# Quantised two-layer cross-attention, feed-forward block, then routed mixture of experts

A Trainium2 kernel in raw Bass, and a series of changes to it. Each change is traced through the code, then its result is given.

The kernel runs each engine as its own instruction stream and orders the streams only by counting semaphores. The tensor engine transposes weights, context and tokens through PSUM. It then runs `attention_steps` over 16 groups of four batches, with two attention layers offset by two steps, and afterwards the feed-forward products, the router and the expert layers. `act` evacuates operands, computes the exponentials and copies the transposed probabilities; `dve` takes maxima and sums and adds each layer's output to its input; `pool` multiplies by the inverse sums. The eight PSUM banks are reused from phase to phase, and several semaphores are seeded so that the first wait on a buffer passes. Dummy matmuls from `keep_busy` and `fill`, which carry no semaphore increment, stand where the tensor engine would otherwise idle.

## The inputs

The reference program's inputs, by name, type and shape:

~~~text
x: float32 [64, 128, 128]
ctx_768: float32 [64, 77, 96]
L0_xattn_W_d2v: float32 [128, 96]
L0_xattn_b_d2v: float32 [128]
L0_xattn_W_img: float32 [128, 128]
L0_xattn_b_img: float32 [128]
L0_xattn_W_txt: float32 [128, 128]
L0_xattn_b_txt: float32 [128]
L0_xattn_W_att0: float32 [64, 128]
L0_xattn_b_att0: float32 [64]
L0_xattn_W_att1: float32 [64, 128]
L0_xattn_b_att1: float32 [64]
L0_xattn_W_f1: float32 [512, 256]
L0_xattn_b_f1: float32 [512]
L0_xattn_W_f2: float32 [128, 512]
L0_xattn_b_f2: float32 [128]
L0_ffn_router_w: float32 [8, 128]
L0_ffn_W1: float32 [8, 128, 512]
L0_ffn_b1: float32 [8, 512]
L0_ffn_W2: float32 [8, 512, 128]
L0_ffn_b2: float32 [8, 128]
~~~

## The kernel

This version passes the check below. Parts that the changes do not touch are left out, as marked.

~~~python
from contextlib import ExitStack
import numpy as np
import concourse.bass as bass
from concourse import mybir
F32 = mybir.dt.float32
BF16 = mybir.dt.bfloat16
I32 = mybir.dt.int32
I16 = mybir.dt.int16
ALU = mybir.AluOpType
ACT = mybir.ActivationFunctionType
AX = mybir.AxisListType.X
P = 128
B = 64
S = 128
E = 128
CT = 77
DC = 96
KV = 64
FF = 512
NC = FF // P
NX = 8
T = B * S
GB = 4
G = B // GB
GT = GB * S
GC = GB * CT
CP = 112
CJ = B * CT // CP
CAP = int(np.ceil(T / NX * 1.25))
NT = T // P + NX
USED = NT - 1
RING = 12
DEPTH = 4
LAG = 10
HS = G // 2
SC = 16
NQ = CJ // 4
QC = 4 * CP
NP = 4
PC = B * CT // NP
XP = 8
OWN = (0, 3, 6)
AG = 5
GR = 4
XW = E + 2
MAGIC = 12582912.0
EPS = 1e-5
LEVELS = 7
HALF = 4 ** LEVELS
HT = 16
FAR = 32768
WIDTHS = (DC, E, E, E, E, NC * 2 * E, FF)
COUNTS = (E * DC, E * E, E * E, KV * E, KV * E, FF * 2 * E, E * FF)
D2V, IMG, TXT, ATT0, ATT1, F1, F2 = range(7)
NSMALL = 7 + NC + 3
Q_CTX, Q_VIS, Q_IMG, Q_X, Q_CAT, Q_H = range(6)
def wait(eng, sem, value):
    if not isinstance(value, int) or value > 0:
        eng.wait_ge(sem, value)
def wait_alone(eng, sem, value, passed):
    if not isinstance(value, int) or value > 0:
        eng.wait_ge(sem, value)
        eng.sem_inc(passed, 1)
def for_loop(eng, start, end, body):
    with eng.Fori(start, end) as i:
        body(i)
class Chain:
    def __init__(self, eng, sem):
        self.eng, self.sem, self.base, self.count = eng, sem, 0, 0
    def link(self, ins):
        ins.then_inc(self.sem, 1)
        self.count += 1
    def join(self):
        self.eng.wait_ge(self.sem, self.base + self.count)
# ... lines 75 to 81 left out
def xattn_moe(nc, x, ctx_in, weights, biases, router_w, W1, b1, W2, b2, out):
    rows = nc.dram_tensor("token_rows", (T, XW), F32).ap()
    with ExitStack() as stack:
        def sb(name, shape, dtype=F32):
            return stack.enter_context(nc.sbuf_tensor(name, shape, dtype))
        def sem(name):
            return stack.enter_context(nc.semaphore(name))
        psum = stack.enter_context(nc.psum_tensor("psum", [P, 8, 512], F32))
# ... lines 90 to 110 left out
        attT = sb("attT", [P, 2, 2, KV], BF16)
        f1T = sb("f1T", [P, 2, FF], BF16)
        f2T = sb("f2T", [P, NC, E], BF16)
        small_w = sb("small_w", [NX + NX * NC, E])
# ... lines 115 to 146 left out
        def take(n):
            at[0] += n
            return keys[:, at[0] - n:at[0]]
        fused0 = [take(GT) for _ in range(GR)]
        fused1 = [take(GT) for _ in range(GR)]
        kT = [[take(GC) for _ in range(GR)] for _ in range(2)]
        ktok = [[take(GB * P)[0:CT + 1, :] for _ in range(n)] for n in (2, GR)]
        qb_f = qb[:, :].bitcast(F32)
        prob = [[qb_f[:, (2 * l + n) * GC:(2 * l + n + 1) * GC].rearrange("p (b c) -> p b c", b=GB)
                 for n in range(2)] for l in range(2)]
        probT = [sb(f"probT{l}", [CT + 1, GT]) for l in range(2)]
# ... lines 158 to 167 left out
        def route(n):
            return big[:, n * 512:(n + 1) * 512]
# ... lines 170 to 174 left out
        def take_f(n):
            cut[0] += n
            return xqT_f[:, cut[0] - n:cut[0]]
# ... lines 178 to 223 left out
        s_tr = sem("transposed")
        s_trc = sem("transposed_copied")
        s_trd = sem("transposed_copied_vector")
        s_mm = sem("linear_done")
# ... lines 228 to 312 left out
        WOFF = [sum(WIDTHS[:k]) for k in range(7)]
        def wslice(t, k):
            return t[0:KV if k in (ATT0, ATT1) else P, WOFF[k]:WOFF[k] + WIDTHS[k]]
        def bank(n, width=512, rows_=P):
            return psum[0:rows_, n, 0:width]
        def bank_b(n):
            return psum[:, n, :].bitcast(BF16)
        def c4(i):
            return bass.ds(i * GC, GC)
        def g4(i):
            return bass.ds(i * GT, GT)
        def attention_steps(loop, step):
            for t in range(GR - 1):
                step(t, t, t)
            loop(1, G // GR, lambda r: [step(r * GR + (n - 1), (n - 1) % GR, G - 2) for n in range(GR)])
            for t in range(G - 1, G + 3):
                step(t, t % GR, t)
        def hidden_steps(loop, step):
            for t in range(-1, 5):
                step(t, t % 2, t)
            loop(0, (G - 6) // 2, lambda r: [step(r * 2 + (5 + n), (5 + n) % 2, G - 2) for n in range(2)])
            for t in range(G - 1, G + 4):
                step(t, t % 2, t)
# ... lines 336 to 376 left out
        def _(pool):
# ... lines 378 to 391 left out
            for m in (ident, ident_b):
                pool.affine_select(out=m[:, :], in_=m[:, :], compare_op=ALU.not_equal, fill=1.0, base=0,
                                   pattern=[[-1, P]], channel_multiplier=1).then_inc(s_const, 1)
            pool.affine_select(out=not_before_b[:, :], in_=not_before_b[:, :], compare_op=ALU.is_gt, fill=-1.0, base=0,
                               pattern=[[1, P]], channel_multiplier=-1).then_inc(s_const, 1)
            for d in range(-(P // NX) + 1, P // NX):
                pool.affine_select(out=same_expert[:, :], in_=same_expert[:, :], compare_op=ALU.not_equal, fill=1.0,
                                   base=NX * d, pattern=[[-1, P]], channel_multiplier=1).then_inc(s_cc, 1)
                pool.wait_ge(s_cc, 5 + d + P // NX)
# ... lines 401 to 412 left out
            pool.iota(tile_no[:, :], pattern=[[1, NT]], base=0, channel_multiplier=0,
                      allow_small_or_imprecise_dtypes=True).then_inc(s_const, 1)
            pool.iota(tile_no_b[:, :], pattern=[[1, NT]], base=0, channel_multiplier=0,
                      allow_small_or_imprecise_dtypes=True).then_inc(s_const, 1)
            pool.iota(row_no_b[:, :], pattern=[[1, P]], base=0, channel_multiplier=0,
                      allow_small_or_imprecise_dtypes=True).then_inc(s_const, 1)
            pool.iota(part_no[:, :], pattern=[[0, 1]], base=0, channel_multiplier=1,
                      allow_small_or_imprecise_dtypes=True).then_inc(s_const, 1)
            pool.iota(turn_no[:, :], pattern=[[1, B]], base=1, channel_multiplier=0,
                      allow_small_or_imprecise_dtypes=True).then_inc(s_const, 1)
            pool.wait_ge(s_mmc, 2 * NQ + 2)
            v = feat[:, :].rearrange("p (b a c) -> p b a c", b=B, a=CT // 11)
            so_far = qb_f[:, 4 * GC:4 * GC + B * 11].rearrange("p (b c) -> p b c", b=B)
            parts = [v[:, :, a, :] for a in range(CT // 11)] + [so_far[:, :, c] for c in range(1, 11)]
            for n, new in enumerate(parts[1:]):
# ... lines 428 to 432 left out
            def norm(l, i, n):
                pool.wait_ge(s_r[l], i + 1)
                pr = prob[l][n % 2]
                pool.tensor_tensor(pr, pr, arec[:, l, :].unsqueeze(2).to_broadcast([P, GB, CT]), ALU.mult
                                   ).then_inc(s_p[l], 1)
            def residual(i):
                xr = xall[:, bass.ds(i * GB, GB), 0:E]
                pool.tensor_tensor(xr, xr, bf2[:, :].unsqueeze(1).to_broadcast([P, GB, E]), ALU.add).then_inc(s_res, 1)
            def step(t, n, last):
                if last < G:
                    norm(0, t, n)
                if 2 <= last < G + 2:
                    norm(1, t - 2, n + 2)
                if last < G:
                    residual(t)
            pool.wait_ge(s_small, 16 * NSMALL)
# ... lines 449 to 458 left out
            def gather(a):
                n = a % RING
                wait(pool, s_prep, a - RING + 1)
                pool.indirect_dma_start(xg[n], None, rows, bass.IndirectOffsetOnAxis(ap=src_of[:, a:a + 1], axis=0)
                                        ).then_inc(s_g[n], 16)
            def scatter(a):
                n = a % RING
                pool.wait_ge(s_y, a + 1)
                pool.indirect_dma_start(out_rows, bass.IndirectOffsetOnAxis(ap=dst_of[:, a:a + 1], axis=0), y[n], None,
                                        bounds_check=T - 1, oob_is_err=False).then_inc(s_o[n], 16)
# ... lines 469 to 476 left out
        def _(act):
            def linear(src_bank, dst, k, b):
                return act.activation(dst, src_bank, ACT.Identity, bias=bcol[:, b:b + 1], scale=scale[:, k:k + 1])
# ... lines 480 to 484 left out
            def scale_up(dst, src, k, done):
                act.activation(dst, src, ACT.Identity, bias=magic[0:dst.shape[0], :],
                               scale=inv[0:dst.shape[0], k:k + 1]).then_inc(done, 1)
            act.wait_ge(s_const, 15)
            act.activation(warm[:, :], magic[0:1, :], ACT.Identity, scale=0.0)
# ... lines 490 to 497 left out
            act.copy(attT[:, :, :, :], bank_b(0)[:, 3 * P:4 * P].rearrange("p (l k) -> p l k", l=2)
                     .unsqueeze(2).to_broadcast([P, 2, 2, KV])).then_inc(s_wT, 1)
            for k in range(NQ):
                act.wait_ge(s_tr, k + 1)
                act.copy(qa[0:DC, QC * k:QC * k + QC], bank_b(3 + k % 2)[0:DC, 0:QC]).then_inc(s_trc, 1)
            def linears(first, k):
                for n in range(NQ):
                    act.wait_ge(s_mm, first + n + 1)
                    linear(bank(5 + (first + n) % 2, QC), feat[:, QC * n:QC * n + QC], k, k).then_inc(s_mmc, 1)
# ... lines 507 to 509 left out
            act.wait_ge(s_wtr, 2)
            act.copy(f1T[:, :, :], bank_b(1).rearrange("p (h f) -> p h f", h=2)).then_inc(s_wT, 1)
            act.wait_ge(s_wtr, 3)
            act.copy(f2T[:, :, :], bank_b(2)[:, 0:FF].rearrange("p (c d) -> p c d", c=NC)).then_inc(s_wT, 1)
# ... lines 514 to 518 left out
            def normalise(n):
                act.wait_ge(s_rs0, 2)
                for t in range(n * XP, (n + 1) * XP):
                    m = act.activation(xn[:, t, :], xall[:, t, 0:E], ACT.Identity, bias=tmp[:, 0, t:t + 1],
                                       scale=xall[:, t, E + 1:E + 2])
                m.then_inc(s_xn, 1)
# ... lines 525 to 529 left out
            act.wait_ge(s_sc, 2)
            linears(NQ, IMG)
            for n in range(3, AG):
                normalise(n)
# ... lines 534 to 536 left out
            def scale_tokens(k, done):
                act.wait_ge(s_inv, k + 1)
                w = T // XP
                for n in range(XP):
                    if n not in OWN:
                        scale_up(big[:, w * n:w * n + w], big[:, w * n:w * n + w], k, done)
# ... lines 543 to 545 left out
            for n in range(XP // 2):
                act.wait_ge(s_tr, NQ + n + 1)
                act.copy(xqT[:, w * n:w * n + w], bank_b(n)).then_inc(s_trc, 1)
            act.sem_inc(s_pt[0], 1)
            act.sem_inc(s_pt[1], 1)
            def operands(i, n):
                act.wait_ge(s_fmm, i + 1)
                wait(act, s_up[0], i - (GR - 2))
                linear(bank(0), fused0[n % GR], TXT, TXT).then_inc(s_f, 1)
                for l in range(2):
                    act.wait_ge(s_kmm[l], i + 1)
                    wait(act, s_smm[l], i - (GR - 1))
                    linear(bank(1 + l, GC), kT[l][n % GR], ATT0 + l, ATT0 + l).then_inc(s_k[l], 1)
            def key_tokens(i, n):
                act.wait_ge(s_kt, i + 1)
                for l in range(2):
                    wait(act, s_av[l], i - (GR - 2) if l else i)
                    v = bank(7, GB * P, CT).rearrange("p (b l k) -> p b l k", b=GB, l=2)[:, :, l:l + 1, :]
                    m = act.activation(ktok[l][n % (GR if l else 2)][0:CT, :].rearrange("p (b a k) -> p b a k", b=GB, a=2),
                                       v.to_broadcast([CT, GB, 2, KV]), ACT.Copy,
                                       scale=scale[0:CT, ATT0 + l:ATT0 + l + 1])
                m.then_inc(s_ktc, 1)
            def exp(l, i, n):
                act.wait_ge(s_sub[l], i + 2)
                pr = prob[l][n % 2]
                act.activation(pr, pr, ACT.Exp, scale=float(E) ** -0.5).then_inc(s_e[l], 1)
            def probs_out(l, i):
                act.wait_ge(s_t[l], i + 2)
                act.wait_ge(s_av[l], i + 1)
                act.copy(probT[l][0:CT, :], bank(3 + l, 512, CT)).then_inc(s_pt[l], 1)
            def step(t, n, last):
                if 1 <= last < G + 1:
                    probs_out(0, t - 1)
                if last < G:
                    exp(0, t, n)
                if 3 <= last:
                    probs_out(1, t - 3)
                if 2 <= last < G + 2:
                    exp(1, t - 2, n + 2)
                if last < G - 1:
                    operands(t + 1, n + 1)
                if last < G:
                    key_tokens(t, n)
            act.wait_ge(s_sc, 4)
# ... lines 590 to 600 left out
            def relu(h, c):
                products = hint[c // 2][:, 2 * h:2 * h + 2, c % 2, :]
                act.activation(u[h % 2][:, c, :].rearrange("p (g n) -> p g n", g=2), products, ACT.Relu,
                               bias=h_bias[:, c:c + 1], scale=h_scale[:, :]).then_inc(s_relu, 1)
            def sqrt2(k):
                act.wait_ge(s_var2, k + 1)
                act.activation(tmp[:, 3, 0:SC], tmp[:, 2, 0:SC], ACT.Sqrt).then_inc(s_std2, 1)
            def x1T_out(i):
                act.wait_ge(s_x2t, i + 1)
                wait(act, s_lt, i - 1)
                act.copy(xsT[i % 2], bank(2 + i % 2)).then_inc(s_x2c, 1)
# ... lines 612 to 628 left out
            act.wait_ge(s_d, 1)
            act.activation(route(0), route(0), ACT.Exp).then_inc(s_ex, 1)
            for i in range(B // HT):
                act.wait_ge(s_ht, i + 1)
                act.activation(hot_tile[:, i * HT:(i + 1) * HT, 0, :], hot[:, i * HT:(i + 1) * HT, :], ACT.Copy,
                               scale=part_no[:, :]).then_inc(s_hp, 1)
            def gathered_out(a, n):
                act.wait_ge(s_gt, a + 1)
                wait(act, s_l1, a - (DEPTH - 1))
                act.copy(gT[n % DEPTH], bank(n % 2, P)).then_inc(s_gc, 1)
            def hidden_out(a, n):
                act.wait_ge(s_l1, a + 1)
                wait(act, s_l2, a - (DEPTH - 1))
                for c in range(NC - 1):
                    m = act.activation(hT[n % DEPTH][:, P * c:P * c + P], bank(2 + n % 2)[:, P * c:P * c + P],
                                       ACT.Relu, bias=b1_now[n % DEPTH][:, c:c + 1])
                m.then_inc(s_hc, 1)
            gathered_out(0, 0)
            gathered_out(1, 1)
            for a in range(RING):
                gathered_out(a + 2, a + 2)
                hidden_out(a, a)
            with act.Fori(1, NT // RING - 1) as r:
                for n in range(RING):
                    gathered_out(r * RING + (n + 2), n + 2)
                    hidden_out(r * RING + n, n)
            for a in range(NT - RING, USED):
                if a + 2 < USED:
                    gathered_out(a + 2, a + 2)
                hidden_out(a, a)
        @block.tensor
        def _(pe):
            pe.sem_inc(s_trc, 2)
            pe.sem_inc(s_mmc, 2)
            def spread_max(k):
                pe.wait_ge(s_amax, k + 1)
                pe.transpose(psum[0:1, 7, 0:P], amax[:, k:k + 1], ident[:, :]).then_inc(s_grow, 1)
                pe.wait_ge(s_gm, k + 1)
                pe.matmul(psum[:, 7, P + k:P + k + 1], ones[0:1, :], gmax[0:1, k:k + 1],
                          start=True, stop=True).then_inc(s_gcol, 1)
            pe.wait_ge(s_const, 15)
            spread_max(Q_CTX)
            pe.wait_ge(s_wsum, 7)
            pe.matmul(bank(6, 7), ones[:, :], wsum[:, :], start=True, stop=True).then_inc(s_wtot, 1)
            pe.wait_ge(s_wq, 5)
            for k in (D2V, IMG, TXT):
                pe.transpose(bank_b(0)[0:WIDTHS[k], P * k:P * k + P], wslice(wq, k), ident_b[:, :])
            pe.transpose(bank_b(0)[:, 3 * P:3 * P + KV], wslice(wq, ATT0), ident_b[0:KV, 0:KV])
            pe.transpose(bank_b(0)[:, 3 * P + KV:4 * P], wslice(wq, ATT1), ident_b[0:KV, 0:KV]).then_inc(s_wtr, 1)
            cq = ctx_q.rearrange("p (j d) -> p j d", j=CJ)
            for k in range(NQ):
                pe.wait_ge(s_trc, k + 1)
                pe.wait_ge(s_cq, (4 * k + 3) * NP // CJ + 1)
                for j in range(4):
                    m = pe.transpose(bank_b(3 + k % 2)[0:DC, CP * j:CP * j + CP], cq[:, 4 * k + j, :],
                                     ident_b[0:CP, 0:CP])
                m.then_inc(s_tr, 1)
            pe.wait_ge(s_wq, 7)
            f1q = wslice(wq, F1).rearrange("p (c h i) -> p c h i", c=NC, h=2)
            for c in range(NC):
                for h in range(2):
                    m = pe.transpose(bank_b(1)[:, h * FF + c * P:h * FF + c * P + P], f1q[:, c, h, :], ident_b[:, :])
            m.then_inc(s_wtr, 1)
            f2q = wslice(wq, F2).rearrange("p (c i) -> p c i", c=NC)
            for c in range(NC):
                m = pe.transpose(bank_b(2)[:, c * P:c * P + P], f2q[:, c, :], ident_b[:, :])
            m.then_inc(s_wtr, 1)
            pe.wait_ge(s_small, 16 * NSMALL)
            pe.wait_ge(s_inv, Q_CTX + 1)
            pe.wait_ge(s_rwm, 1)
            pe.transpose(bank(7, NX + NX * NC), small_w[:, :], ident[0:NX + NX * NC, 0:NX + NX * NC]).then_inc(s_wtr, 1)
            def linears(first, w, src, pieces=None):
                for n in range(NQ):
                    pe.wait_ge(s_mmc, first + n + 1)
                    if pieces is not None:
                        pe.wait_ge(pieces, (QC * n + QC - 1) // PC + 1)
                    pe.matmul(bank(5 + (first + n) % 2, QC), w, src[:, QC * n:QC * n + QC],
                              start=True, stop=True).then_inc(s_mm, 1)
            pe.wait_ge(s_wT, 3)
            pe.wait_ge(s_trc, NQ + 2)
            linears(0, wT[0:DC, 0:P], qa[0:DC, :])
            pe.wait_ge(s_wT, 6)
            pe.wait_ge(s_rw, 1)
            spread_max(Q_VIS)
            linears(NQ, wT[:, P:2 * P], qb, s_vq)
            def keep_busy(n, columns):
                for _ in range(n):
                    pe.matmul(columns, f1T[:, 0, 0:P], f1T[:, 0, 0:columns.shape[-1]], start=True, stop=True)
            spread_max(Q_IMG)
            spread_max(Q_X)
            keep_busy(4, bank(3))
            pe.wait_ge(s_trc, NQ + 2)
            pe.wait_ge(s_mmc, 2 * NQ + 2)
            w = T // XP
            for n in range(XP):
                pe.wait_ge(s_xq, n + 1)
                for j in range(B // XP):
                    m = pe.transpose(bank_b(n)[:, P * j:P * j + P], tok_b[:, w * n + P * j:w * n + P * j + P],
                                     ident_b[:, :])
                m.then_inc(s_tr, 1)
            pe.wait_ge(s_trc, NQ + 2 + 1)
            keep_busy(4, bank(0))
            for l in range(2):
                pe.sem_inc(s_av[l], 1)
                pe.sem_inc(s_t[l], 1)
            def project(i):
                wait(pe, s_f, i)
                pe.matmul(bank(0), wT[:, 2 * P:3 * P], xqT[:, g4(i)], start=True, stop=True).then_inc(s_fmm, 1)
            def keys_product(l, i):
                wait(pe, s_sub[l], i + 1 if l == 0 else i - 1)
                wait(pe, s_k[l], i)
                pe.matmul(bank(1 + l, GC), attT[:, l, :, :].rearrange("p a k -> p (a k)"), qa[:, c4(i)],
                          start=True, stop=True).then_inc(s_kmm[l], 1)
            def key_tokens_product(i, n):
                wait(pe, s_ktc, i)
                for b in range(GB):
                    m = pe.matmul(bank(7, GB * P, CT)[:, P * b:P * b + P].rearrange("p (l k) -> p l k", l=2),
                                  qa[:, bass.ds(i * GC + CT * b, CT)], attT[:, :, 0, :], start=True, stop=True)
                m.then_inc(s_kt, 1)
            def fill(n):
                keep_busy(n, bank(6))
            def scores(l, i, n, keys_read):
                pe.wait_ge(s_f if l == 0 else s_up[0], i + 1 + l)
                pe.wait_ge(s_k[l], keys_read)
                src = fused1 if l else fused0
                for b in range(GB):
                    m = pe.matmul(bank(1 + l)[:, CT * b:CT * b + CT], src[n % GR][:, P * b:P * b + P],
                                  kT[l][n % GR][:, CT * b:CT * b + CT], start=True, stop=True)
                m.then_inc(s_smm[l], 1)
            def turn(l, i, n):
                pe.wait_ge(s_p[l], i + 1)
                pe.wait_ge(s_pt[l], i + 1)
                for b in range(GB):
                    m = pe.transpose(bank(3 + l, 512, CT)[:, P * b:P * b + P], prob[l][n % 2][:, b, :], ident[:, :])
                m.then_inc(s_t[l], 1)
            def attend(l, i, n):
                pe.wait_ge(s_pt[l], i + 2)
                pe.wait_ge(s_ktc, i + 1)
                pe.wait_ge(s_up[l], i + 1)
                for b in range(GB):
                    m = pe.matmul(bank(5 + l)[:, P * b:P * b + P],
                                  ktok[l][n % (GR if l else 2)][:, P * b:P * b + P],
                                  probT[l][:, P * b:P * b + P], start=True, stop=True)
                m.then_inc(s_av[l], 1)
            def step(t, n, last):
                if last < GR - 1:
                    fill(3)
                if last < G:
                    scores(0, t, n, t + 1)
                if 2 <= last < G + 2:
                    scores(1, t - 2, n + 2, t + 1 if last < G else G)
                if 1 <= last < GR - 1:
                    fill(3)
                if 1 <= last < G + 1:
                    turn(0, t - 1, n + 1)
                if 3 <= last:
                    turn(1, t - 3, n + 1)
                if last < GR - 1:
                    fill(2)
                if last < G - 1:
                    project(t + 1)
                    keys_product(0, t + 1)
                if 1 <= last < GR - 1:
                    fill(2)
                if 1 <= last < G + 1:
                    attend(0, t - 1, n - 1)
                if last < G - 1:
                    keys_product(1, t + 1)
                if 3 <= last:
                    attend(1, t - 3, n - 3)
                if last < G:
                    key_tokens_product(t, n)
            pe.wait_ge(s_trd, XP // 2)
            pe.wait_ge(s_trc, NQ + 2 + XP // 2)
            pe.wait_ge(s_iq, NP)
            pe.wait_ge(s_p1, 2)
            pe.wait_ge(s_ktb, 16 * (2 + GR))
            keys_product(0, 0)
            keys_product(1, 0)
            project(0)
            fill(3)
            attention_steps(lambda a, b, body: for_loop(pe, a, b, body), step)
            keep_busy(5, bank(0))
            spread_max(Q_CAT)
            keep_busy(10, bank(0))
            def hidden(i, c, b):
                pe.matmul(bank(b), f1T[:, 0, P * c:P * c + P], tok_b[:, g4(i)], start=True, stop=False)
                return pe.matmul(bank(b).rearrange("p (b s) -> p b s", b=GB), f1T[:, 1, P * c:P * c + P],
                                 avg_q[:, bass.ds(i * GB, GB)].unsqueeze(2).to_broadcast([P, GB, S]),
                                 start=False, stop=True)
            pe.sem_inc(s_hcp, 4)
            def hidden_chunks(i, n, r):
                if n == 0:
                    pe.wait_ge(s_catq, r + 2)
                for pair in range(2):
                    pe.wait_ge(s_hcp, i * 2 + (pair + 1))
                    hidden(i, 2 * pair, 4 * n + 2 * pair)
                    hidden(i, 2 * pair + 1, 4 * n + 2 * pair + 1).then_inc(s_h, 1)
            with pe.Fori(0, G // 2) as r:
                for n in range(2):
                    hidden_chunks(r * 2 + n, n, r)
            spread_max(Q_H)
            keep_busy(17, bank(0))
            def out_product(i):
                pe.wait_ge(s_hq, i // 2 + 1)
                wait(pe, s_x1, i - 1)
                for b in range(GB):
                    at = (i % 2) * GT + P * b
                    for c in range(NC):
                        m = pe.matmul(bank(i % 2)[:, P * b:P * b + P], hq[i // 2 % 2][:, c, at:at + P], f2T[:, c, :],
                                      start=(c == 0), stop=(c == NC - 1))
                m.then_inc(s_f2, 1)
            def turn_x1(i):
                pe.wait_ge(s_x1, i + 1)
                wait(pe, s_x2c, i - 1)
                for b in range(GB):
                    m = pe.transpose(bank(2 + i % 2)[:, P * b:P * b + P], xall[:, i * GB + b, 0:E], ident[:, :])
                m.then_inc(s_x2t, 1)
            def logits(i):
                pe.wait_ge(s_x2c, i + 1)
                pe.matmul(bank(4), rw_wide[:, P - NX - NX * i:2 * P - NX - NX * i], xsT[i % 2], start=i == 0,
                          stop=i == G - 1).then_inc(s_lt, 1)
            pe.wait_ge(s_rw, 1)
            for i in range(G + 2):
                if i < G:
                    out_product(i)
                if 1 <= i <= G:
                    turn_x1(i - 1)
                if i >= 2:
                    logits(i - 2)
            pe.wait_ge(s_ltc, 1)
            for b in range(GB):
                m = pe.transpose(bank(5)[:, P * b:P * b + P], route(9)[:, P * b:P * b + P], ident[:, :])
            m.then_inc(s_lg, 1)
            pe.wait_ge(s_v, 1)
            for n in range(4):
                m = pe.transpose(bank(0)[:, P * n:P * n + P], route(2)[:, P * n:P * n + P], ident[:, :])
            m.then_inc(s_vt, 1)
            with pe.Fori(0, 2 * LEVELS) as k:
                pe.wait_ge(s_cnt, k + 1)
                pe.matmul(bank(1, 3), same_expert[:, :], cnt[:, :], start=True, stop=True).then_inc(s_cnt2, 1)
            pe.wait_ge(s_thr, 1)
            pe.transpose(psum[0:1, 2, 0:P], thr[:, :], ident[:, :]).then_inc(s_thr_r, 1)
            pe.wait_ge(s_thr_c, 1)
            pe.matmul(bank(3, NX), ones[0:1, :], t64[0][0:1, 0:NX], start=True, stop=True).then_inc(s_thr_s, 1)
            above, ties, final = (tok_b[:, n * 512:(n + 1) * 512] for n in range(3))
            pe.wait_ge(s_ms, 1)
            pe.matmul(bank(4), ones_b[:, :], above, start=True, stop=True)
            pe.matmul(bank(5), ones_b[:, :], ties, start=True, stop=True)
            pe.matmul(bank(6), not_before_b[:, :], ties, start=True, stop=True).then_inc(s_ps, 1)
            pe.wait_ge(s_ms, 2)
            pe.matmul(bank(0), ones_b[:, :], final, start=True, stop=True)
            pe.matmul(bank(1), not_before_b[:, :], final, start=True, stop=True).then_inc(s_ps, 1)
            def place(i):
                pe.wait_ge(s_hr, i + 1)
                pe.wait_ge(s_hp, i + 1)
                pe.wait_ge(s_hu, i + 1)
                rows_, tiles = hot_row[:, i * HT:(i + 1) * HT, :], hot_tile[:, i * HT:(i + 1) * HT, :, :]
                for t in range(HT):
                    m = pe.matmul(bank(2, 2 * NT), rows_[:, t, :], tiles[:, t, :, :].rearrange("p a c -> p (a c)"),
                                  start=i == 0 and t == 0, stop=i == B // HT - 1 and t == HT - 1)
                m.then_inc(s_inv_mm, 1)
            for i in range(B // HT):
                place(i)
            pe.wait_ge(s_idx, 3)
            pe.wait_ge(s_moe, 16 * 10)
            def turn_rows(a, n):
                pe.wait_ge(s_prep, a + 1)
                wait(pe, s_gc, a - 1)
                pe.transpose(bank(n % 2, P), gn[n % DEPTH], ident[:, :]).then_inc(s_gt, 1)
            def layer1(a, n):
                pe.wait_ge(s_gc, a + 1)
                wait(pe, s_hc, a - 1)
                wait(pe, s_hd, a - 1)
                for c in range(NC):
                    dst = bank(2 + n % 2)[:, P * c:P * c + P] if c < NC - 1 else bank(6 + n % 2, P)
                    m = pe.matmul(dst, w1_now[n % DEPTH][:, P * c:P * c + P], gT[n % DEPTH], start=True, stop=True)
                m.then_inc(s_l1, 1)
            def layer2(a, n):
                e = pe.value_load(expert_of[0:1, bass.ds(a, 1)], min_val=0, max_val=NX - 1)
                pe.wait_ge(s_hc, a + 1)
                pe.wait_ge(s_hd, a + 1)
                wait(pe, s_y, a - 1)
                for c in range(NC):
                    m = pe.matmul(bank(4 + n % 2, E), hT[n % DEPTH][:, P * c:P * c + P],
                                  w2s[:, bass.ds(e, 1), c, :].rearrange("p e d -> p (e d)"),
                                  start=(c == 0), stop=(c == NC - 1))
                m.then_inc(s_l2, 1)
# ... lines 917 to 935 left out
        def _(dve):
            ch = Chain(dve, s_dve)
            def do(ins):
                ch.link(ins)
                ch.join()
# ... lines 941 to 958 left out
                def sums():
                    dve.wait_ge(ready, count)
                    ch.link(dve.tensor_tensor(a, me, mo, ALU.add))
                    ch.link(dve.tensor_tensor(b_, me, mo, ALU.subtract))
                    ch.link(dve.tensor_tensor(v, m2e, m2o, ALU.add))
                def square():
                    ch.join()
                    dve.tensor_scalar(mean, a, 0.5, None, ALU.mult).then_inc(s_mean, 1)
                    ch.link(dve.tensor_tensor(b_, b_, b_, ALU.mult))
                def combine():
                    ch.join()
                    ch.link(dve.scalar_tensor_tensor(v, b_, float(E) / 4, v, ALU.mult, ALU.add))
                def finish():
                    ch.join()
                    dve.tensor_scalar(v, v, 1.0 / E, EPS, ALU.mult, ALU.add).then_inc(done, 1)
# ... lines 974 to 976 left out
            for n in range(NP):
                dve.wait_ge(s_ctx[n], 16)
                ch.link(dve.tensor_reduce(part[0:CP, 0, n:n + 1], ctx_raw[0:CP, w * n:w * n + w], AX, ALU.max,
                                          apply_absolute_value=True))
            ch.join()
            dve.tensor_reduce(amax[0:CP, Q_CTX:Q_CTX + 1], part[0:CP, 0, 0:NP], AX, ALU.max).then_inc(s_amax, 1)
            def weight_sums(which):
                dve.wait_ge(s_w, 16 * 7)
                for k in which:
                    rows_ = KV if k in (ATT0, ATT1) else P
                    dve.tensor_reduce(wsum[0:rows_, k:k + 1], wslice(wraw, k), AX, ALU.add,
                                      apply_absolute_value=True).then_inc(s_wsum, 1)
            def ctx_magic_off(n):
                dve.wait_ge(s_fs, n + 1)
                dve.tensor_scalar(ctx_q[:, w * n:w * n + w], ctx_raw[0:CP, w * n:w * n + w], MAGIC, None, ALU.subtract
                                  ).then_inc(s_cq, 1)
# ... lines 993 to 1027 left out
            def less_mean(n):
                t = slice(n * 2 * GB, (n + 1) * 2 * GB)
                ch.link(dve.tensor_tensor(xn[:, t, :], xall[:, t, 0:E], xall[:, t, E:E + 1].to_broadcast([P, 2 * GB, E]),
                                          ALU.subtract))
            def over_deviation(n):
                t = slice(n * 2 * GB, (n + 1) * 2 * GB)
                ch.link(dve.tensor_tensor(xn[:, t, :], xn[:, t, :],
                                          xall[:, t, E + 1:E + 2].to_broadcast([P, 2 * GB, E]), ALU.mult))
            def maxima(first, pieces=range(NP)):
                for n in pieces:
                    dve.wait_ge(s_mmc, first + 2 + -(-PC * (n + 1) // QC))
                    ch.link(dve.tensor_reduce(part[:, 0, n:n + 1], feat[:, PC * n:PC * n + PC], AX, ALU.max,
                                              apply_absolute_value=True))
                ch.join()
            def take_magic_off(dst, first, done, meanwhile=()):
# ... lines 1043 to 1062 left out
            def ln_max(n, lo, hi):
                ch.link(dve.tensor_reduce(part[:, 1, n:n + 1], big[:, lo * T // XP:hi * T // XP], AX, ALU.max,
                                          apply_absolute_value=True))
            ln_max(0, AG, XP)
            maxima(NQ)
            dve.tensor_reduce(amax[:, Q_IMG:Q_IMG + 1], part[:, 0, 0:NP], AX, ALU.max).then_inc(s_amax, 1)
            dve.wait_ge(s_xn, 3)
# ... lines 1070 to 1089 left out
            for n in range(XP // 2, XP):
                dve.wait_ge(s_tr, NQ + n + 1)
                dve.tensor_copy(xqT[:, w * n:w * n + w], bank_b(n)).then_inc(s_trd, 1)
            for l in range(2):
                dve.sem_inc(s_sub[l], 1)
                dve.sem_inc(s_up[l], 1)
            def scores_in(l):
                return bank(1 + l, GC).rearrange("p (b c) -> p b c", b=GB)
            def maximum(l, i):
                dve.wait_ge(s_smm[l], i + 1)
                dve.tensor_reduce(amx[:, l, :], scores_in(l), AX, ALU.max).then_inc(s_mx[l], 1)
            def less_max(l, i, n):
                dve.wait_ge(s_mx[l], i + 1)
                wait(dve, s_t[l], i)
                dve.tensor_tensor(prob[l][n % 2], scores_in(l), amx[:, l, :].unsqueeze(2).to_broadcast([P, GB, CT]),
                                  ALU.subtract).then_inc(s_sub[l], 1)
            def total(l, i, n):
                dve.wait_ge(s_e[l], i + 1)
                dve.tensor_reduce(asum[:, l, :], prob[l][n % 2], AX, ALU.add).then_inc(s_sum[l], 1)
            def invert(l, i):
                dve.wait_ge(s_sum[l], i + 1)
                wait(dve, s_p[l], i)
                dve.reciprocal(arec[:, l, :], asum[:, l, :]).then_inc(s_r[l], 1)
            def update(l, i, n):
                dve.wait_ge(s_av[l], i + 2)
                dst, src = (big[:, g4(i)], fused1[n % GR]) if l else (fused1[n % GR], fused0[n % GR])
                dve.scalar_tensor_tensor(dst, bank(5 + l), 0.1, src, ALU.mult, ALU.add).then_inc(s_up[l], 1)
            def maximum_fused(i):
                dve.wait_ge(s_up[1], i + 2)
                dve.tensor_reduce(part[:, 2, bass.ds(i, 1)], big[:, g4(i)], AX, ALU.max,
                                  apply_absolute_value=True).then_inc(s_fm, 1)
            def step(t, n, last):
                first, second = last < G, 2 <= last < G + 2
                if first:
                    maximum(0, t)
                if second:
                    maximum(1, t - 2)
                if first:
                    less_max(0, t, n)
                if second:
                    less_max(1, t - 2, n + 2)
                if first:
                    total(0, t, n)
                if second:
                    total(1, t - 2, n + 2)
                if first:
                    invert(0, t)
                if second:
                    invert(1, t - 2)
                if 1 <= last < G + 1:
                    update(0, t - 1, n - 1)
                if 3 <= last:
                    update(1, t - 3, n - 3)
                    maximum_fused(t - 3)
            attention_steps(lambda a, b, body: for_loop(dve, a, b, body), step)
            dve.wait_ge(s_avg, CT // 11 - 1 + 10)
            do(dve.tensor_scalar(avg[:, :], avg[:, :], 1.0 / CT, None, ALU.mult))
            ch.link(dve.tensor_reduce(part[:, 3, 0:1], avg[:, :], AX, ALU.max, apply_absolute_value=True))
            dve.wait_ge(s_fm, G)
            ch.join()
# ... lines 1150 to 1181 left out
            def quantise_hidden(h):
                dve.wait_ge(s_relu, (h + 1) * NC)
                wait(dve, s_f2, 2 * h - 2)
                dve.tensor_scalar(hq[h % 2], u[h % 2], MAGIC, MAGIC, ALU.add, ALU.subtract).then_inc(s_hq, 1)
            def x1(i):
                xr = xall[:, i * GB:(i + 1) * GB, 0:E]
                dve.wait_ge(s_f2, i + 1)
                dve.scalar_tensor_tensor(xr, bank(i % 2).rearrange("p (b d) -> p b d", b=GB), scale[:, F2:F2 + 1],
                                         xr, ALU.mult, ALU.add).then_inc(s_x1, 1)
# ... lines 1191 to 1198 left out
            def statistics(k):
                t = slice(k * SC, (k + 1) * SC)
                return layer_norm_steps(stats[:, t, :], xall[:, t, E], SC, s_bn, (k + 1) * (SC // GB), s_var2)
            def inverse_deviation(k):
                dve.wait_ge(s_std2, k + 1)
                dve.wait_ge(s_mean, k + 2)
                dve.reciprocal(xall[:, k * SC:(k + 1) * SC, E + 1], tmp[:, 3, 0:SC]).then_inc(s_rs, 1)
# ... lines 1206 to 1221 left out
            def v3(ap):
                return ap.rearrange("p (t e) -> p t e", e=NX)
            def over_e(ap):
                return ap.unsqueeze(2).to_broadcast([P, B, NX])
            def over_t(ap):
                return ap.unsqueeze(1).to_broadcast([P, B, NX])
            def by_group(ap):
                return ap.rearrange("p (g b) -> p g b", b=GB)
# ... lines 1230 to 1286 left out
            def et(ap):
                return ap.rearrange("p (e t) -> p t e", e=NX)
            ch.link(dve.tensor_tensor(et(above), v3(route(2)), over_t(thr8[:, :]), ALU.is_gt))
            do(dve.tensor_tensor(v3(route(0)), v3(route(2)), over_t(thr8[:, :]), ALU.is_equal))
            dve.tensor_tensor(et(ties), v3(route(0)), v3(route(1)), ALU.mult).then_inc(s_ms, 1)
            def earlier(columns, rows_, full):
                do(dve.tensor_tensor_scan(full, seg[:, :], columns, 0.0, ALU.mult, ALU.add))
                do(dve.tensor_tensor(v3(route(7)), et(full), et(rows_), ALU.add))
            dve.wait_ge(s_ps, 1)
# ... lines 1296 to 1368 left out
            def result(a, n):
                dve.wait_ge(s_l2, a + 1)
                dve.tensor_tensor(y[n % RING], bank(4 + n % 2, E), y[n % RING], ALU.add).then_inc(s_y, 1)
# ... lines 1372 to 1378 left out
            def body(r):
                for n in range(RING):
                    prepare(r * RING + (n + 3), n + 3, (r + ((n + 3) // RING + 1)) * 16)
                    hidden_out(r * RING + n, n)
                    result(r * RING + (n - 2), n - 2)
# ... lines 1384 to 1390 left out
_WEIGHTS = ["d2v", "img", "txt", "att0", "att1", "f1", "f2"]
def kernel(**inputs):
# ... lines 1393 to 1396 left out
    def given(name):
        a = np.ascontiguousarray(inputs[name])
        arrays[f"in_{name}"] = a
        return nc.dram_tensor(f"in_{name}", a.shape, mybir.dt.from_np(a.dtype), kind="ExternalInput").ap()
# ... lines 1401 to 1403 left out
    out = nc.dram_tensor("out_0", (B, S, E), F32, kind="ExternalOutput").ap()
# ... lines 1405 to 1408 left out
~~~

## The check

Each version is built for the chip and then run in the instruction-level simulator with its race detector on. The run must end, and the outputs must be finite and agree with the reference within bounds. A version can fail by a data race (a PSUM bank conflict among them), a semaphore race, a deadlock, NaN or inf, wrong values, a read of memory that it has not written, or a refusal by the build. The simulator fills memory that was never written with NaN and refuses most reads of bytes that still belong to an earlier tile.

## Change 1, to the kernel above

~~~diff
--- before.py
+++ after.py
@@ -711,12 +711,8 @@
             pe.wait_ge(s_rw, 1)
             spread_max(Q_VIS)
             linears(NQ, wT[:, P:2 * P], qb, s_vq)
-            def keep_busy(n, columns):
-                for _ in range(n):
-                    pe.matmul(columns, f1T[:, 0, 0:P], f1T[:, 0, 0:columns.shape[-1]], start=True, stop=True)
             spread_max(Q_IMG)
             spread_max(Q_X)
-            keep_busy(4, bank(3))
             pe.wait_ge(s_trc, NQ + 2)
             pe.wait_ge(s_mmc, 2 * NQ + 2)
             w = T // XP
@@ -726,8 +722,6 @@
                     m = pe.transpose(bank_b(n)[:, P * j:P * j + P], tok_b[:, w * n + P * j:w * n + P * j + P],
                                      ident_b[:, :])
                 m.then_inc(s_tr, 1)
-            pe.wait_ge(s_trc, NQ + 2 + 1)
-            keep_busy(4, bank(0))
             for l in range(2):
                 pe.sem_inc(s_av[l], 1)
                 pe.sem_inc(s_t[l], 1)
@@ -745,8 +739,6 @@
                     m = pe.matmul(bank(7, GB * P, CT)[:, P * b:P * b + P].rearrange("p (l k) -> p l k", l=2),
                                   qa[:, bass.ds(i * GC + CT * b, CT)], attT[:, :, 0, :], start=True, stop=True)
                 m.then_inc(s_kt, 1)
-            def fill(n):
-                keep_busy(n, bank(6))
             def scores(l, i, n, keys_read):
                 pe.wait_ge(s_f if l == 0 else s_up[0], i + 1 + l)
                 pe.wait_ge(s_k[l], keys_read)
@@ -771,25 +763,17 @@
                                   probT[l][:, P * b:P * b + P], start=True, stop=True)
                 m.then_inc(s_av[l], 1)
             def step(t, n, last):
-                if last < GR - 1:
-                    fill(3)
                 if last < G:
                     scores(0, t, n, t + 1)
                 if 2 <= last < G + 2:
                     scores(1, t - 2, n + 2, t + 1 if last < G else G)
-                if 1 <= last < GR - 1:
-                    fill(3)
                 if 1 <= last < G + 1:
                     turn(0, t - 1, n + 1)
                 if 3 <= last:
                     turn(1, t - 3, n + 1)
-                if last < GR - 1:
-                    fill(2)
                 if last < G - 1:
                     project(t + 1)
                     keys_product(0, t + 1)
-                if 1 <= last < GR - 1:
-                    fill(2)
                 if 1 <= last < G + 1:
                     attend(0, t - 1, n - 1)
                 if last < G - 1:
@@ -806,11 +790,8 @@
             keys_product(0, 0)
             keys_product(1, 0)
             project(0)
-            fill(3)
             attention_steps(lambda a, b, body: for_loop(pe, a, b, body), step)
-            keep_busy(5, bank(0))
             spread_max(Q_CAT)
-            keep_busy(10, bank(0))
             def hidden(i, c, b):
                 pe.matmul(bank(b), f1T[:, 0, P * c:P * c + P], tok_b[:, g4(i)], start=True, stop=False)
                 return pe.matmul(bank(b).rearrange("p (b s) -> p b s", b=GB), f1T[:, 1, P * c:P * c + P],
@@ -828,7 +809,6 @@
                 for n in range(2):
                     hidden_chunks(r * 2 + n, n, r)
             spread_max(Q_H)
-            keep_busy(17, bank(0))
             def out_product(i):
                 pe.wait_ge(s_hq, i // 2 + 1)
                 wait(pe, s_x1, i - 1)
~~~

The change deletes `keep_busy` and `fill` with all their calls on the tensor engine, and the wait `pe.wait_ge(s_trc, NQ + 2 + 1)` that stood before one of them. Two things are to be checked: whether `project(0)` writes `bank(0)` only after `act` has copied `bank_b(0)` into `xqT`, and whether no reader of `bank(0)`, `bank(3)` or `bank(6)` depends on what the deleted matmuls wrote.

`act` copies `bank_b(0)` to `bank_b(3)` into `xqT`, and each copy adds one to `s_trc`. Before them the semaphore stands at 13: 2 from `pe.sem_inc(s_trc, 2)` and 11 from the context copies. Ahead of `project(0)` the line `pe.wait_ge(s_trc, NQ + 2 + XP // 2)` remains and asks for 17, which is 13 plus all four copies. The deleted wait asked only for 14. `project(0)` therefore writes `bank(0)` after the copy.

The deleted matmuls carry no `then_inc`, so no count moves. Each reader has its own writer. `bank_b(3)` and `bank_b(6)` are filled by eight transposes of 128 bf16 columns, the whole 2 KiB, before they are copied. `project` writes all 512 columns of `bank(0)` with `start=True`. `attend(1, ...)` writes 4 × 128 = 512 columns of `bank(6)` with `start=True`, and `update` reads them at `s_av[1]` of i + 2. `hidden` and `out_product` also open each group with a start flag, so neither old data nor old written-bits reach a reader.

Verdict: it passes the check.

Result: the version passed the check.

## Change 2, to the kernel above

~~~diff
--- before.py
+++ after.py
@@ -746,7 +746,7 @@
                                   qa[:, bass.ds(i * GC + CT * b, CT)], attT[:, :, 0, :], start=True, stop=True)
                 m.then_inc(s_kt, 1)
             def fill(n):
-                keep_busy(n, bank(6))
+                keep_busy(n, bank(1)[:, GC + 4:512])
             def scores(l, i, n, keys_read):
                 pe.wait_ge(s_f if l == 0 else s_up[0], i + 1 + l)
                 pe.wait_ge(s_k[l], keys_read)
@@ -772,24 +772,24 @@
                 m.then_inc(s_av[l], 1)
             def step(t, n, last):
                 if last < GR - 1:
-                    fill(3)
+                    fill(6)
                 if last < G:
                     scores(0, t, n, t + 1)
                 if 2 <= last < G + 2:
                     scores(1, t - 2, n + 2, t + 1 if last < G else G)
                 if 1 <= last < GR - 1:
-                    fill(3)
+                    fill(6)
                 if 1 <= last < G + 1:
                     turn(0, t - 1, n + 1)
                 if 3 <= last:
                     turn(1, t - 3, n + 1)
                 if last < GR - 1:
-                    fill(2)
+                    fill(4)
                 if last < G - 1:
                     project(t + 1)
                     keys_product(0, t + 1)
                 if 1 <= last < GR - 1:
-                    fill(2)
+                    fill(4)
                 if 1 <= last < G + 1:
                     attend(0, t - 1, n - 1)
                 if last < G - 1:
@@ -806,7 +806,7 @@
             keys_product(0, 0)
             keys_product(1, 0)
             project(0)
-            fill(3)
+            fill(6)
             attention_steps(lambda a, b, body: for_loop(pe, a, b, body), step)
             keep_busy(5, bank(0))
             spread_max(Q_CAT)
~~~

The change moves the output of `fill` from `bank(6)` to columns `GC + 4` to 512 of `bank(1)` and doubles the count at each call of `fill`. Two things are to be checked: whether no `fill` matmul can run while `act` or `dve` reads `bank(1)`, and whether the `start=True` of those matmuls leaves the results of `keys_product` and `scores` in `bank(1)` intact.

`fill` now writes columns 312 to 511 of bank 1, and `keys_product(0, 0)` writes columns 0 to 307. On `act`, `operands` at i = 0 waits for `s_fmm` at 1, given by `project(0)`, and for `s_kmm[0]` at 1, then reads `bank(1 + l, GC)` with l = 0. Behind `project(0)` the tensor engine issues `fill(6)` and the six matmuls that open step 0. Its first wait for this read is `pe.wait_ge(s_k[l], keys_read)` in `scores(0, 0, 0, 1)`, which comes after all twelve.

Nothing orders these twelve writes against the read. Distinct columns do not help: the PSUM page of the Trainium skill says that two engines collide by bank and 32-partition quadrant, and both sides use all 128 partitions. In steps 1 and 2 the `fill(6)` behind `scores` meets `maximum` on `dve` in the same way, but later.

The second place holds. `start=True` clears written-bits, not data, and `keys_product` and `scores` never accumulate across matmuls. The unordered accesses to bank 1 are a data race.

Verdict: it fails with a data race.

Result: the version failed with a data race.

~~~text
PsumBankConflict: PSUM bank conflict (core 0): Activation READ(psum) and the earlier PE WRITE(psum) both use PSUM bank 1, partitions 0-31, and nothing orders them: the earlier instruction is PE instruction #180 and engine Activation is only synchronized with PE instructions through #168. Two engines may not access one 2048-byte PSUM bank within the same 32-partition quadrant at the same time, reads included and whether or not their bytes overlap (here partitions 0-127 on PE and 0-127 on Activation): the bank is one single-ported RAM per partition and the hardware does not arbitrate. On trn2 the NEFF runs to completion and NRT reports TRAINIUM_NC_ERROR_TYPE_PSUM_COLLISION (NRT_EXEC_COMPLETED_WITH_ERR, code 1004), a colliding read can return corrupted data and a colliding Activation or DVE write is mostly dropped; measured for every pairing of a PE write, an Activation read or write and a DVE read or write in one block, clean across quadrants and across banks. Order the two with a semaphore wait, or put them on different banks. (neuron-cc's scheduler fences such pairs, in a pass concourse does not run; Tile serializes the accesses to each PSUM bank.)
[cut]
~~~

## Change 3, to the kernel above

~~~diff
--- before.py
+++ after.py
@@ -772,24 +772,24 @@
                 m.then_inc(s_av[l], 1)
             def step(t, n, last):
                 if last < GR - 1:
-                    fill(3)
+                    fill(6)
                 if last < G:
                     scores(0, t, n, t + 1)
                 if 2 <= last < G + 2:
                     scores(1, t - 2, n + 2, t + 1 if last < G else G)
                 if 1 <= last < GR - 1:
-                    fill(3)
+                    fill(6)
                 if 1 <= last < G + 1:
                     turn(0, t - 1, n + 1)
                 if 3 <= last:
                     turn(1, t - 3, n + 1)
                 if last < GR - 1:
-                    fill(2)
+                    fill(4)
                 if last < G - 1:
                     project(t + 1)
                     keys_product(0, t + 1)
                 if 1 <= last < GR - 1:
-                    fill(2)
+                    fill(4)
                 if 1 <= last < G + 1:
                     attend(0, t - 1, n - 1)
                 if last < G - 1:
@@ -806,7 +806,7 @@
             keys_product(0, 0)
             keys_product(1, 0)
             project(0)
-            fill(3)
+            fill(6)
             attention_steps(lambda a, b, body: for_loop(pe, a, b, body), step)
             keep_busy(5, bank(0))
             spread_max(Q_CAT)
~~~

The change doubles the number of dummy matmuls at each call of `fill`, which still writes `bank(6)`. Two things are to be checked: whether every `fill` comes before the first `attend(1, ...)` whose result `update` reads from `bank(6)`, and whether `dve` has finished copying `bank_b(6)` into `xqT` before the first `fill` overwrites it.

`fill` is called once before `attention_steps`, and inside `step` only under `last < GR - 1`, so in steps 0, 1 and 2. `attend(1, t - 3, n - 3)` stands under `3 <= last`, so it first runs in step 3. The new counts are 6 matmuls ahead of the steps, 10 in step 0 and 20 in each of steps 1 and 2: 56, all ahead of `attend(1, ...)`. The TensorE page of the Trainium skill states that matmuls start and complete in program order. `attend(1, 0)` then rewrites 4 × 128 = 512 columns with `start=True`, and `update(1, 0)` waits for `s_av[1]` at 2, the seed plus that attend. No dummy value is read.

`dve` copies `bank_b(4)` to `bank_b(7)`, one `s_trd` each, and `pe.wait_ge(s_trd, XP // 2)` asks for all four ahead of `keys_product(0, 0)` and the first `fill`. During steps 0 to 2 `act` reads banks 0, 1, 2, 3 and 7, and `dve` reads 1, 2 and 5. Bank 6 belongs to the tensor engine alone.

Verdict: it passes the check.

Result: the version passed the check.

## Change 4, on top of change 1

~~~diff
--- before.py
+++ after.py
@@ -711,8 +711,12 @@
             pe.wait_ge(s_rw, 1)
             spread_max(Q_VIS)
             linears(NQ, wT[:, P:2 * P], qb, s_vq)
+            def keep_busy(n, columns):
+                for _ in range(n):
+                    pe.matmul(columns, f1T[:, 0, 0:P], f1T[:, 0, 0:columns.shape[-1]], start=True, stop=True)
             spread_max(Q_IMG)
             spread_max(Q_X)
+            keep_busy(4, bank(3))
             pe.wait_ge(s_trc, NQ + 2)
             pe.wait_ge(s_mmc, 2 * NQ + 2)
             w = T // XP
@@ -722,6 +726,8 @@
                     m = pe.transpose(bank_b(n)[:, P * j:P * j + P], tok_b[:, w * n + P * j:w * n + P * j + P],
                                      ident_b[:, :])
                 m.then_inc(s_tr, 1)
+            pe.wait_ge(s_trc, NQ + 2 + 1)
+            keep_busy(4, bank(0))
             for l in range(2):
                 pe.sem_inc(s_av[l], 1)
                 pe.sem_inc(s_t[l], 1)
~~~

The change puts back `keep_busy`, its calls on `bank(3)` and `bank(0)` around the token transposes, and the wait on `s_trc` before the second call. Two things are to be checked: whether `s_trc` at `NQ + 2 + 1` means that `act` has copied `bank_b(0)`, and whether `f1T` is written and `bank(3)` is drained when the first call runs.

`s_trc` receives 2 from `pe.sem_inc(s_trc, 2)` and 11 from the context copies, which makes `NQ + 2` = 13. The next loop of `act` that raises `s_trc` copies `bank_b(0)` first, so 14 takes that copy; the PSUM page of the Trainium skill calls the ScalarE queue strict FIFO, so a later copy cannot stand in for it. The dummies then overwrite a drained `bank(0)`, and `project(0)` rewrites all 512 columns with `start=True` before `operands` reads them at `s_fmm`.

In `act`'s stream the copy into `f1T` stands ahead of `linears(NQ, IMG)`. The last product of the tensor engine's own second `linears` waits for `s_mmc` at 22. Of these 2 are seeded and one `linears` call gives 11, so at least 9 come from `linears(NQ, IMG)`, behind the `f1T` copy. `bank(3)` held context transposes of even k, and `pe.wait_ge(s_trc, NQ + 2)` ahead of the first `linears` covers all 11 context copies. Afterwards the transposes of n = 3 rewrite the whole bank before `act` reads `bank_b(3)`.

Verdict: it passes the check.

Result: the version passed the check.

## Change 5, to the kernel above

~~~diff
--- before.py
+++ after.py
@@ -806,11 +806,8 @@
             keys_product(0, 0)
             keys_product(1, 0)
             project(0)
-            fill(3)
             attention_steps(lambda a, b, body: for_loop(pe, a, b, body), step)
-            keep_busy(5, bank(0))
             spread_max(Q_CAT)
-            keep_busy(10, bank(0))
             def hidden(i, c, b):
                 pe.matmul(bank(b), f1T[:, 0, P * c:P * c + P], tok_b[:, g4(i)], start=True, stop=False)
                 return pe.matmul(bank(b).rearrange("p (b s) -> p b s", b=GB), f1T[:, 1, P * c:P * c + P],
~~~

The change removes `fill(3)` before `attention_steps` and the two `keep_busy` calls on `bank(0)` around `spread_max(Q_CAT)`. Two things are to be checked: whether `hidden` first writes `bank(0)` only after the last `linear` of `operands` has read it, and whether `spread_max(Q_CAT)` writes bank 7 of `psum` only after the last `key_tokens` has read it.

`project` runs for i = 0 to 15, the last time in step 14. For each i the `linear(bank(0), ...)` in `operands` raises `s_f` once, to 16 in the end. In step 15 `scores(0, 15, ...)` waits on `s_f` for `i + 1 + l` = 16. That wait stands ahead of `spread_max(Q_CAT)` and of `hidden` in the tensor engine's stream, so `act` has made the last of these reads of `bank(0)` when `hidden` first writes it. That group opens with `start=True` over all 512 columns and needs nothing from the removed dummies.

`key_tokens` at i = 15 raises `s_ktc` to 16 on its second activation, behind both reads of `bank(7)`. In step 16 `attend(0, 15, ...)` waits on `s_ktc` for `i + 1` = 16, and steps 16 to 18 all precede `spread_max(Q_CAT)`. Bank 7 is free by then.

The removed `fill(3)` wrote bank 6, which `attend(1, 0)` rewrites in full before `update` reads it. The 3 + 5 + 10 = 18 removed matmuls carry no wait and no increment.

Verdict: it passes the check.

Result: the version passed the check.
